# A change to a kernel

A Trainium2 kernel in raw Bass. Each change is traced through the code before it is run; then its result is given, and at the end why.

## The inputs

From the reference program:

~~~python
kernel_name = 'mk_gnn_resnorm_d2_gnn_r32_2594b8'
~~~

The reference program's inputs, by name, type and shape:

~~~text
x: float32 [3125, 16]
src: int32 [103125]
dst: int32 [103125]
edge_attr_13: float32 [103125, 13]
L0_gnn_W1: float32 [16, 16]
L0_gnn_b1: float32 [16]
L0_gnn_W2: float32 [16, 16]
L0_gnn_b2: float32 [16]
L1_gnn_fnet_w1: float32 [13, 32]
L1_gnn_fnet_b1: float32 [32]
L1_gnn_fnet_w2: float32 [32, 256]
L1_gnn_fnet_b2: float32 [256]
L1_gnn_gru_w_ih: float32 [48, 16]
L1_gnn_gru_w_hh: float32 [48, 16]
L1_gnn_gru_b_ih: float32 [48]
L1_gnn_gru_b_hh: float32 [48]
~~~

## The kernel

This version passes the check below. Parts that the changes do not touch are left out, as marked.

~~~python
import concourse.bass as bass
from concourse import mybir
from contextlib import ExitStack
NODES, FEAT, EDGES, EDGE_FEAT, HIDDEN = 3125, 16, 103125, 13, 32
P = 125
NT = NODES // P
TILES = EDGES // P
CH = 11
CHUNKS = TILES // CH
POOL_T = 5
PE_T = CH - POOL_T
KEYS = 5
EC = PE_T * P
WIN = 8
SLOTS = CH * WIN
SPAN = 64
BLK = 456
BLOCKS = 7
ACCW = BLK * BLOCKS
BASE, TURN = 32, 64
GATES = 3 * FEAT
CW = CH * HIDDEN
XW = CH * WIN * FEAT
QUADS = 17
DEG, GCN1, GCN2, GRU1, GRU2 = range(5)
def gnn_kernel(nc, x_in, src_in, src_flat, keys_in, dst_in, first_in, edge_t, w1_in, b1_in, gw1_in, gb1_in, gw2_in, gb2_in,
               w2_in, b2_in, wih_t, whh_t, bih_in, bhh_in, ident_in, iota_in, slot_in, out):
    f32, i32, bf16, f16 = mybir.dt.float32, mybir.dt.int32, mybir.dt.bfloat16, mybir.dt.float16
    ALU, ACT, AX = mybir.AluOpType, mybir.ActivationFunctionType, mybir.AxisListType
    ds = bass.ds
    ctx = ExitStack()
    with ctx:
        def sb(name, shape, dt=f32):
            return ctx.enter_context(nc.sbuf_tensor(name, shape, dt))
        def sem(name):
            return ctx.enter_context(nc.semaphore(name))
        src_i = sb("src_i", [P, TILES], i32)
# ... lines 38 to 44 left out
        iota = sb("iota", [P, BLK])
# ... lines 46 to 56 left out
        gw_self = [sb(f"gw_self{k}", [TURN + FEAT, FEAT])[TURN:TURN + FEAT, :] for k in range(2)]
        bih = sb("bih", [P, GATES])
        bhh = sb("bhh", [P, GATES])
        keys = sb("keys", [P, KEYS])
        low_hot = sb("low_hot", [P, TILES, KEYS], bf16)
        idx = [sb(f"idx{s}", [P, POOL_T], i32) for s in range(4)]
        xsrc = [sb(f"xsrc{s}", [P, CH, FEAT]) for s in range(4)]
        key_row = [sb(f"key_row{s}", [P, EC], f16) for s in range(4)]
        key_hot = [sb(f"key_hot{s}", [P, KEYS * EC + 128 - P], bf16) for s in range(2)]
        window = [sb(f"window{s}", [P, SLOTS]) for s in range(2)]
        hidden_ring = [sb(f"hidden_ring{s}", [P, CW]) for s in range(2)]
        sums_sb = [sb(f"sums_sb{s}", [128, CW]) for s in range(2)]
        xsum_sb = [sb(f"xsum_sb{s}", [FEAT, SLOTS]) for s in range(2)]
        slots_sb = [sb(f"slots_sb{s}", [SLOTS, FEAT]) for s in range(2)]
        place = [sb(f"place{s}", [SLOTS, SPAN]) for s in range(2)]
        dst_i = hidden[:, 6 * TILES:7 * TILES].bitcast(i32)
        low_f, key_f, key_p = (hidden[:, k * TILES:(k + 1) * TILES] for k in (2, 3, 4))
# ... lines 74 to 85 left out
        x0 = sb("x0", [P, NT, FEAT])
        x1 = sb("x1", [P, NT, FEAT])
        table = sb("table", [P, NT, FEAT])
        parts = sb("parts", [P, 3, NT, FEAT], bf16)
        picked = sb("picked", [P, PE_T, KEYS, FEAT])
        y = sb("y", [P, NT, FEAT])
        z = sb("z", [P, NT, FEAT])
        dinv = sb("dinv", [P, NT, 1])
# ... lines 94 to 100 left out
        g_x = sb("g_x", [P, FEAT])
        g_hidden = hidden_ring[1][:, 0:HIDDEN]
        g_hidden_t = hidden_ring[0][0:HIDDEN, 0:P]
        g_prod = picked[:, :, :, :].rearrange("p j b f -> p (j b) f")[:, 0:FEAT, :]
        g_msg = sb("g_msg", [P, FEAT])
        bank = [ctx.enter_context(nc.psum_tensor(f"bank{i}", [128, 512], f32)) for i in range(8)]
        sum_bank, slot_bank, place_bank, mlp_bank = bank[0:2], bank[2:4], bank[4:6], bank[7]
        def pick_bank(ph, s):
            return bank[6] if ph == GCN1 else bank[6 + s]
        tables = [None] + [nc.dram_tensor(f"table_dram{k}", [NODES, FEAT], f32).ap() for k in range(1, 5)]
        keys_dram = nc.dram_tensor("keys_dram", [P, TILES], f16).ap()
        keys_flat = keys_dram.rearrange("(o p) t -> o (p t)", o=1)
# ... lines 113 to 122 left out
        idx_ready = sem("idx_ready")
        gather_turn = sem("gather_turn")
        load_turn = sem("load_turn")
        gathered = [None] + [[sem(f"gathered{k}_{s}") for s in range(4)] for k in range(1, 5)]
        keys_made = sem("keys_made")
        keys_stored = sem("keys_stored")
        key_row_in = [sem(f"key_row_in{s}") for s in range(4)]
        key_hot_ready = sem("key_hot_ready")
        parts_ready = sem("parts_ready")
        pick_done = sem("pick_done")
        picked_low = sem("picked_low")
        xsrc_ready = sem("xsrc_ready")
# ... lines 135 to 140 left out
        slots_copied = sem("slots_copied")
        placed = sem("placed")
        added = sem("added")
# ... lines 144 to 157 left out
        table_ready = sem("table_ready")
        table_stored = sem("table_stored")
# ... lines 160 to 172 left out
        N_CONSTS = 23
        SLOT_USES = [len(range(r, CHUNKS, 4)) for r in range(4)]
        ROOTS = (DEG, GCN2, GRU2)
        def steps(eng, step):
            for c in range(4):
                step(c, c % 2, c % 4, c // 4 + 1)
            with eng.Fori(0, QUADS) as i:
                for k in range(4, 8):
                    step(i * 4 + k, k % 2, k % 4, i + (k // 4 + 1))
            for c in (72, 73, 74):
                step(c, c % 2, c % 4, c // 4 + 1)
        def later(c, n):
            return not isinstance(c, int) or c >= n
        def within(c, ahead):
            return not isinstance(c, int) or c + ahead < CHUNKS
        def acc_view(t):
            return acc[:, 0:NODES].rearrange("f (p t) -> f t p", t=NT)[:, t, :]
        block = ctx.enter_context(nc.Block())
        @block.sync
        def _(sp):
# ... lines 193 to 209 left out
            for to, what in loads:
                sp.dma_start(to, what).then_inc(consts_in, 16)
            sp.wait_ge(keys_made, 1)
            sp.dma_start(keys_dram, key_f16).then_inc(keys_stored, 16)
            sp.wait_ge(keys_stored, 16)
            def load_keys(ph, c, r):
                if later(c, 4):
                    sp.wait_ge(key_hot_ready, c + ((ph - GCN1) * CHUNKS - 3))
                    sp.sem_inc(load_turn, 1)
                sp.dma_start(key_row[r][:, :], keys_flat[:, ds(c * (CH * P) + POOL_T * P, EC)].to_broadcast([P, EC])
                             ).then_inc(key_row_in[r], 16)
            def load_edges(c, s):
                if later(c, 2):
                    sp.wait_ge(mlp_done, c - 1)
                    sp.sem_inc(load_turn, 1)
                sp.dma_start(edges_sb[s][0:EDGE_FEAT, :], edge_t[:, ds(c * (CH * P), CH * P)]).then_inc(edges_in[s], 16)
            sp.wait_ge(flag_ready, 1)
            general = sp.value_load(flag_i[0:1, 0:1], min_val=0, max_val=1)
            for k in range(1, 5):
                sp.wait_ge(table_ready, k)
                sp.dma_start(tables[k].rearrange("(p t) f -> p t f", t=NT), table[:, :, :]).then_inc(table_stored, 16)
                def step(c, s, r, n):
                    if within(c, 2):
                        load_keys(k, c + 2, (r + 2) % 4)
                    if k == GCN1:
                        load_edges(c, s)
# ... lines 236 to 248 left out
        def _(pool):
            pool.wait_ge(flag_ready, 1)
            general = pool.value_load(flag_i[0:1, 0:1], min_val=0, max_val=1)
            for ph in range(GCN1, GRU2 + 1):
                pool.wait_ge(table_stored, 16 * ph)
                with pool.If(general < 1):
                    def gather(c, s, r, n):
                        pool.wait_ge(idx_ready, c + (1 + (ph - 1) * CHUNKS))
                        if later(c, 4):
                            pool.wait_ge(summed, c + (ph * CHUNKS - 3))
                        pool.sem_inc(gather_turn, 1)
                        for j in range(POOL_T):
                            pool.indirect_dma_start(
                                out=xsrc[r][:, j, :], out_offset=None, in_=tables[ph],
                                in_offset=bass.IndirectOffsetOnAxis(ap=idx[r][:, j:j + 1], axis=0)
                            ).then_inc(gathered[ph][r], 16)
                    steps(pool, gather)
                with pool.Else():
# ... lines 267 to 275 left out
        def _(act):
# ... lines 277 to 279 left out
            def relu_hidden(c, s, r, n):
                act.wait_ge(mlp_done, c + 1)
                nc.scalar.activation(hidden[:, ds(c * CW, CW)], mlp_bank[0:P, 0:CW], ACT.Relu).then_inc(hidden_ready, 1)
            def copy_hidden(ph, c, s):
                if later(c, 2):
                    act.wait_ge(summed, c + (ph * CHUNKS - 1))
                nc.scalar.activation(hidden_ring[s][:, :], hidden[:, ds(c * CW, CW)], ACT.Copy).then_inc(hidden_copied, 1)
            def copy_window(ph, c, s):
                if later(c, 2):
                    act.wait_ge(summed, c + (ph * CHUNKS - 1))
                nc.scalar.activation(window[s][:, :].rearrange("p (j n) -> p j n", n=WIN), onehot[:, ds(c * CH, CH), :], ACT.Copy
                                     ).then_inc(window_copied, 1)
            def copy_sums(ph, c, s):
                act.wait_ge(summed, c + (1 + ph * CHUNKS))
                if later(c, 2):
                    act.wait_ge(slotted, c + (ph * CHUNKS - 1))
                if ph >= GRU1:
                    nc.scalar.activation(sums_sb[s][:, :], sum_bank[s][:, 0:CW], ACT.Copy)
                nc.scalar.activation(xsum_sb[s][:, :], sum_bank[s][0:FEAT, CW:CW + SLOTS], ACT.Copy).then_inc(xsum_copied, 1)
            def copy_slots(ph, c, s):
                act.wait_ge(slotted, c + (1 + ph * CHUNKS))
                if later(c, 2):
                    act.wait_ge(placed, c + (ph * CHUNKS - 1))
                nc.scalar.activation(slots_sb[s][:, :], slot_bank[s][0:SLOTS, 0:FEAT], ACT.Copy).then_inc(slots_copied, 1)
            for ph in range(DEG, GRU2 + 1):
                if ph == GRU1:
                    act.wait_ge(hidden_ready, CHUNKS)
# ... lines 307 to 313 left out
                    def step(c, s, r, n):
                        if ph == GCN1:
                            relu_hidden(c, s, r, n)
                        if ph > DEG:
                            copy_window(ph, c, s)
                        if ph >= GRU1:
                            copy_hidden(ph, c, s)
                        copy_sums(ph, c, s)
                        if later(c, 1):
                            copy_slots(ph, c - 1, 1 - s)
# ... lines 324 to 342 left out
        def _(dve):
            chained = [0]
            def link(ins):
                chained[0] += 1
                ins.then_inc(v_step, 1)
                dve.wait_ge(v_step, chained[0])
            for free in (g_blocks, g_added, g_transposed, g_prod_ready):
                dve.sem_inc(free, 1)
            nc.vector.memset(ones[:, :], 1.0)
            nc.vector.memset(ones_half[:, :], 1.0)
            for s in range(2):
                nc.vector.memset(key_hot[s][:, KEYS * EC:], 0.0)
            link(nc.vector.memset(first_f[:, :], 1.0))
            dve.wait_ge(ints_in, 80)
            nc.vector.tensor_copy(first_f[0:CH, :], first_i[:, :])
            nc.vector.tensor_copy(dst_f[:, :], dst_i).then_inc(dst_ready, 1)
            dve.wait_ge(dst_ready, 1)
            dve.wait_ge(consts_in, 16 * (N_CONSTS + 1))
            for src, twice in ((low_f.bitcast(i32), key_f), (src_i[:, :], key_p)):
                link(nc.vector.tensor_copy(twice, src))
                link(nc.vector.tensor_scalar(twice, twice, -2.0, 1.0 / KEYS, ALU.add, ALU.mult))
                link(nc.vector.tensor_scalar(twice, twice, 12582912.0, None, ALU.add))
                link(nc.vector.tensor_scalar(twice, twice, -12582912.0, None, ALU.add))
            nc.vector.tensor_copy(key_f16, key_f).then_inc(keys_made, 1)
            link(nc.vector.tensor_copy(low_f, src_i[:, :]))
            link(nc.vector.scalar_tensor_tensor(low_f, key_p, -float(KEYS), low_f, ALU.mult, ALU.add))
            link(nc.vector.tensor_tensor(low_hot[:, :, :], low_f.rearrange("p (t o) -> p t o", o=1).to_broadcast([P, TILES, KEYS]),
                                         iota[:, 0:KEYS].rearrange("p (o w) -> p o w", o=1).to_broadcast([P, TILES, KEYS]),
                                         ALU.is_equal))
            dve.wait_ge(bases_ready, 1)
            half = 35 * CH
            rel = hidden[:, 0:TILES]
# ... lines 375 to 399 left out
            general = dve.value_load(flag_i[0:1, 0:1], min_val=0, max_val=1)
            def window_first(c):
                return dve.value_load(first_dst[0:1, ds(c * CH, 1)], min_val=0, max_val=NODES - 1)
            def add_placed(ph, c, s, first):
                dve.wait_ge(placed, c + (1 + ph * CHUNKS))
                if later(c, 1):
                    dve.wait_ge(added, c + ph * CHUNKS)
                nodes = acc[:, ds(first, SPAN)]
                nc.vector.tensor_tensor(nodes, nodes, place_bank[s][0:FEAT, 0:SPAN], ALU.add).then_inc(added, 1)
            def take_idx(ph, c, r, n):
                if later(c, 4):
                    dve.wait_ge(gathered[ph][r], (n - 1) * (16 * POOL_T))
                nc.vector.tensor_copy(idx[r][:, :], src_i[:, ds(c * CH, POOL_T)]).then_inc(idx_ready, 1)
            def make_key_hot(ph, c, s, r, n):
                dve.wait_ge(key_row_in[r], (n + (ph - GCN1) * SLOT_USES[r]) * 16)
                if later(c, 2):
                    dve.wait_ge(pick_done, c + ((ph - GCN1) * CHUNKS - 1))
                for a in range(KEYS):
                    last = nc.vector.tensor_scalar(key_hot[s][:, a * EC:(a + 1) * EC], key_row[r][:, :], keys[:, a:a + 1], None, ALU.is_equal)
                last.then_inc(key_hot_ready, 1)
            def pick_low(ph, c, s, r):
                dve.wait_ge(pick_done, c + (1 + (ph - GCN1) * CHUNKS))
                if later(c, 4):
                    dve.wait_ge(summed, c + (ph * CHUNKS - 3))
                if later(c, 1):
                    dve.wait_ge(xsrc_ready, c + (ph - GCN1) * CHUNKS)
                nc.vector.tensor_tensor(
                    picked[:, :, :, :].rearrange("p j b f -> p (j b) f"),
                    pick_bank(ph, s)[0:P, 0:PE_T * KEYS * FEAT].rearrange("p (m f) -> p m f", f=FEAT),
                    low_hot[:, ds(c * CH + POOL_T, PE_T), :].rearrange("p j (b o) -> p (j b) o", o=1)
                    .to_broadcast([P, PE_T * KEYS, FEAT]), ALU.mult).then_inc(picked_low, 1)
                dve.wait_ge(picked_low, c + (1 + (ph - GCN1) * CHUNKS))
                nc.vector.tensor_reduce(xsrc[r][:, POOL_T:CH, :], picked[:, :, :, :].rearrange("p j b f -> p j f b"),
                                        AX.X, ALU.add).then_inc(xsrc_ready, 1)
            def split_table():
                link(nc.vector.tensor_copy(parts[:, 0, :, :], table[:, :, :]))
                link(nc.vector.tensor_tensor(z[:, :, :], table[:, :, :], parts[:, 0, :, :], ALU.subtract))
                link(nc.vector.tensor_copy(parts[:, 1, :, :], z[:, :, :]))
                link(nc.vector.tensor_tensor(z[:, :, :], z[:, :, :], parts[:, 1, :, :], ALU.subtract))
                nc.vector.tensor_copy(parts[:, 2, :, :], z[:, :, :]).then_inc(parts_ready, 1)
            def make_place(ph, c, s):
                if later(c, 2):
                    dve.wait_ge(placed, c + (ph * CHUNKS - 1))
                nc.vector.tensor_scalar(place[s][:, :], iota[0:SLOTS, 0:SPAN], slot_node[:, ds(c, 1)], None,
                                        ALU.is_equal).then_inc(place_ready, 1)
            def widen(ph, c, s, r, n):
                dve.wait_ge(gathered[ph][r], n * (16 * POOL_T))
                if ph >= GRU1:
                    dve.wait_ge(xsrc_ready, c + (1 + (ph - GCN1) * CHUNKS))
                    if later(c, 2):
                        dve.wait_ge(summed, c + (ph * CHUNKS - 1))
                    nc.vector.tensor_tensor(
                        xwin[s].rearrange("p (j n i) -> p j n i", n=WIN, i=FEAT),
                        xsrc[r][:, :, :].rearrange("p j (o i) -> p j o i", o=1).to_broadcast([P, CH, WIN, FEAT]),
                        onehot[:, ds(c * CH, CH), :].rearrange("p j (n o) -> p j n o", o=1).to_broadcast([P, CH, WIN, FEAT]),
                        ALU.mult).then_inc(xwin_ready, 1)
            def normalise(to, turn):
                link(nc.vector.tensor_reduce(stat[:, :, :], y[:, :, :], AX.X, ALU.add))
                link(nc.vector.tensor_scalar(stat[:, :, :], stat[:, :, :], 1.0 / FEAT, None, ALU.mult))
                link(nc.vector.tensor_tensor(y[:, :, :], y[:, :, :], stat[:, :, :].to_broadcast([P, NT, FEAT]), ALU.subtract))
                link(nc.vector.tensor_tensor(z[:, :, :], y[:, :, :], y[:, :, :], ALU.mult))
                link(nc.vector.tensor_reduce(var[:, :, :], z[:, :, :], AX.X, ALU.add))
                nc.vector.tensor_scalar(var[:, :, :], var[:, :, :], 1.0 / FEAT, 1e-5, ALU.mult, ALU.add).then_inc(sqrt_in, 1)
                dve.wait_ge(sqrt_out, turn)
                link(nc.vector.reciprocal(var[:, :, :], var[:, :, :]))
                return nc.vector.tensor_tensor(to, y[:, :, :], var[:, :, :].to_broadcast([P, NT, FEAT]), ALU.mult)
            for ph in range(DEG, GRU2 + 1):
                link(nc.vector.memset(acc[:, :], 0.0))
                with dve.If(general < 1):
                    def step(c, s, r, n):
                        if ph > DEG and within(c, 2):
                            make_key_hot(ph, c + 2, s, (r + 2) % 4, n + (r + 2) // 4)
                        if later(c, 2):
                            first = window_first(c - 2)
                        if ph > DEG:
                            if within(c, 3):
                                take_idx(ph, c + 3, (r + 3) % 4, n + (r + 3) // 4)
                            widen(ph, c, s, r, n)
                        make_place(ph, c, s)
                        if later(c, 2):
                            add_placed(ph, c - 2, s, first)
                        if ph > DEG and within(c, 1):
                            pick_low(ph, c + 1, 1 - s, (r + 1) % 4)
                    if ph > DEG:
# ... lines 484 to 486 left out
                        make_key_hot(ph, 1, 1, 1, 1)
                        pick_low(ph, 0, 0, 0)
                    steps(dve, step)
                    for c in (73, 74):
                        add_placed(ph, c, c % 2, window_first(c))
                    dve.wait_ge(added, (ph + 1) * CHUNKS)
                with dve.Else():
                    if ph == GCN1:
                        dve.wait_ge(mlp_done, CHUNKS)
                    with dve.Fori(0, TILES) as t:
# ... lines 497 to 509 left out
                        if ph >= GRU1:
# ... lines 511 to 514 left out
                            dve.wait_ge(g_prod_ready, t + (2 + (ph - GRU1) * TILES))
                            nc.vector.tensor_reduce(g_msg[:, :], g_prod.rearrange("p i o -> p o i"), AX.X, ALU.add).then_inc(g_msg_ready, 1)
                        dve.wait_ge(g_blocks, t + (2 + ph * TILES))
                        dve.wait_ge(g_added, t + (1 + ph * TILES))
                        for b in range(BLOCKS):
                            part = acc[:, b * BLK:(b + 1) * BLK]
                            last = nc.vector.tensor_tensor(part, part, bank[b][0:FEAT, 0:BLK], ALU.add)
                        last.then_inc(g_added, 1)
                    dve.wait_ge(g_added, 1 + (ph + 1) * TILES)
                dve.nop().then_inc(node_free, 1)
                dve.wait_ge(node_sums, ph + 1)
                if ph == DEG:
                    count = bank[7][0:P, 0:NT * FEAT].rearrange("p (t f) -> p t f", f=FEAT)[:, :, 0:1]
                    nc.vector.tensor_scalar(stat[:, :, :], count, 1.0, None, ALU.max)
                    nc.vector.tensor_scalar(var[:, :, :], count, 1.0, None, ALU.add).then_inc(sqrt_in, 1)
                    dve.wait_ge(sqrt_out, 1)
                    link(nc.vector.reciprocal(dinv[:, :, :], var[:, :, :]))
                    link(nc.vector.reciprocal(inv_deg[:, :, :], stat[:, :, :]))
                    link(nc.vector.memset(scratch[0:EDGE_FEAT + 1, 0:2 * CH * P], 1.0))
                    nc.vector.tensor_tensor(table[:, :, :], x0[:, :, :], dinv[:, :, :].to_broadcast([P, NT, FEAT]),
                                            ALU.mult).then_inc(table_ready, 1)
                    dve.wait_ge(table_ready, 1)
                    split_table()
                elif ph <= GCN2:
                    edges_part, self_part = (bank[b][0:P, 0:NT * FEAT].rearrange("p (t f) -> p t f", f=FEAT) for b in (7, 6))
                    link(nc.vector.tensor_copy(y[:, :, :], edges_part))
                    link(nc.vector.tensor_tensor(y[:, :, :], y[:, :, :], self_part, ALU.add))
                    link(nc.vector.tensor_tensor(y[:, :, :], y[:, :, :], dinv[:, :, :].to_broadcast([P, NT, FEAT]), ALU.mult))
                    link(nc.vector.tensor_tensor(y[:, :, :], y[:, :, :], gb[ph - GCN1][:, :].rearrange("p (o f) -> p o f", o=1)
                                                 .to_broadcast([P, NT, FEAT]), ALU.add))
                    dve.wait_ge(table_stored, 16 * ph)
                    dve.wait_ge(table_turned, ph)
                    if ph == GCN1:
                        link(nc.vector.tensor_scalar(y[:, :, :], y[:, :, :], 0.0, None, ALU.max))
                        nc.vector.tensor_tensor(table[:, :, :], y[:, :, :], dinv[:, :, :].to_broadcast([P, NT, FEAT]),
                                                ALU.mult).then_inc(table_ready, 1)
                    else:
                        link(nc.vector.tensor_tensor(y[:, :, :], y[:, :, :], x0[:, :, :], ALU.add))
                        link(normalise(x1[:, :, :], 2))
                        nc.vector.tensor_copy(table[:, :, :], x1[:, :, :]).then_inc(table_ready, 1)
                    dve.wait_ge(table_ready, ph + 1)
                    split_table()
                else:
                    def wide3(ap, w):
                        return ap.to_broadcast([P, NT, w])
                    def bias(ap, w):
                        return ap.rearrange("p (o g) -> p o g", o=1).to_broadcast([P, NT, w])
# ... lines 562 to 578 left out
                    if ph == GRU1:
                        dve.wait_ge(table_stored, 16 * ph)
                        dve.wait_ge(table_turned, ph)
                        nc.vector.tensor_copy(table[:, :, :], y[:, :, :]).then_inc(table_ready, 1)
                        dve.wait_ge(table_ready, ph + 1)
                        split_table()
                    else:
                        link(nc.vector.tensor_tensor(y[:, :, :], y[:, :, :], x1[:, :, :], ALU.add))
                        link(normalise(z[:, :, :], 3))
                        nc.vector.tensor_copy(y[:, :, :], z[:, :, :]).then_inc(out_ready, 1)
        @block.tensor
        def _(pe):
# ... lines 591 to 602 left out
            def edge_mlp(c, s, r, n):
                pe.wait_ge(edges_in[s], (n * 2 - 1 + r // 2) * 16)
                if later(c, 1):
                    pe.wait_ge(hidden_ready, c)
                for j in range(CH):
                    last = mm(mlp_bank[0:P, j * HIDDEN:(j + 1) * HIDDEN], edges_sb[s][:, j * P:(j + 1) * P],
                              w1b1[:, :], start=True, stop=True)
                last.then_inc(mlp_done, 1)
            def pick(ph, c, s):
                pe.wait_ge(key_hot_ready, c + (1 + (ph - GCN1) * CHUNKS))
                behind = 1 if ph == GCN1 else 2
                if later(c, behind):
                    pe.wait_ge(picked_low, c + ((ph - GCN1) * CHUNKS + 1 - behind))
                for j in range(PE_T):
                    to = pick_bank(ph, s)[:, j * KEYS * FEAT:(j + 1) * KEYS * FEAT]
                    for a in range(KEYS):
                        for k in range(3):
                            last = mm(to, key_hot[s][:, a * EC + j * P:a * EC + j * P + 128], parts[:, k, a * KEYS:(a + 1) * KEYS, :],
                                      start=(a == 0 and k == 0), stop=(a == KEYS - 1 and k == 2))
                last.then_inc(pick_done, 1)
            def window_sums(ph, c, s, r, n):
                if later(c, 2):
                    pe.wait_ge(xsum_copied, c + (ph * CHUNKS - 1))
                if ph == DEG:
                    mm(sum_bank[s][0:FEAT, CW:CW + SLOTS], ones_half[:, :], onehot[:, ds(c * CH, CH), :],
                       start=True, stop=True).then_inc(summed, 1)
                    return
                pe.wait_ge(gathered[ph][r], n * (16 * POOL_T))
                pe.wait_ge(window_copied, c + (1 + (ph - GCN1) * CHUNKS))
                pe.wait_ge(xsrc_ready, c + (1 + (ph - GCN1) * CHUNKS))
                if ph >= GRU1:
                    pe.wait_ge(xwin_ready, c + (1 + (ph - GRU1) * CHUNKS))
                    pe.wait_ge(hidden_copied, c + (1 + (ph - GRU1) * CHUNKS))
                for j in range(CH):
                    if ph >= GRU1:
                        win = xwin[s][:, j * 128:(j + 1) * 128].rearrange("p (n i) -> p n i", i=FEAT)
                        for q in range(4):
                            mm(sum_bank[s][q * 32:(q + 1) * 32, j * 32:(j + 1) * 32],
                               hidden_ring[s][:, j * HIDDEN:(j + 1) * HIDDEN], win[:, :, q * 4:(q + 1) * 4],
                               start=True, stop=True, tile_position=(0, 32 * q))
                    last = mm(sum_bank[s][0:FEAT, CW + j * WIN:CW + (j + 1) * WIN], xsrc[r][:, j, :],
                              window[s][:, j * WIN:(j + 1) * WIN], start=True, stop=True)
                last.then_inc(summed, 1)
            def slot_sums(ph, c, s):
                pe.wait_ge(xsum_copied, c + (1 + ph * CHUNKS))
                if later(c, 2):
                    pe.wait_ge(slots_copied, c + (ph * CHUNKS - 1))
                to = slot_bank[s][0:SLOTS, 0:FEAT]
                if ph >= GRU1:
                    part = sums_sb[s][:, :].rearrange("p (m r) -> p r m", r=4)
                    for r in range(4):
                        mm(to, part[:, r, :], w2q[:, r, :], start=(r == 0), stop=False)
                    mm(to, xsum_sb[s][:, :], b2m[:, :], start=False, stop=True).then_inc(slotted, 1)
                else:
                    mm(to, xsum_sb[s][:, :], ident[0:FEAT, 0:FEAT], start=True, stop=True).then_inc(slotted, 1)
            def place_slots(ph, c, s):
                pe.wait_ge(slots_copied, c + (1 + ph * CHUNKS))
                pe.wait_ge(place_ready, c + (1 + ph * CHUNKS))
                if later(c, 2):
                    pe.wait_ge(added, c + (ph * CHUNKS - 1))
                mm(place_bank[s][0:FEAT, 0:SPAN], slots_sb[s][:, :], place[s][:, :], start=True, stop=True).then_inc(placed, 1)
            for ph in range(DEG, GRU2 + 1):
                if ph > DEG:
                    pe.wait_ge(table_ready, ph)
                    for t in range(NT):
                        last = mm(bank[t // 4][0:FEAT, (t % 4) * P:(t % 4 + 1) * P], table[:, t, :], ident[:, :],
                                  start=True, stop=True)
                    last.then_inc(table_turned, 1)
                    pe.wait_ge(table_t_ready, ph)
                with pe.If(general < 1):
                    def step(c, s, r, n):
                        if later(c, 2):
                            place_slots(ph, c - 2, s)
                        if later(c, 1):
                            slot_sums(ph, c - 1, 1 - s)
                        if ph > DEG and within(c, 1):
                            pick(ph, c + 1, 1 - s)
                        if ph == GCN1:
                            edge_mlp(c, s, r, n)
                        window_sums(ph, c, s, r, n)
                    if ph == GRU1:
                        pe.wait_ge(hidden_ready, CHUNKS)
                    if ph > DEG:
                        pe.wait_ge(parts_ready, ph)
                        pick(ph, 0, 0)
                    steps(pe, step)
# ... lines 689 to 732 left out
def kernel(**inputs):
# ... lines 734 to 736 left out
    def flat(name, shape):
        return np.ascontiguousarray(np.asarray(inputs[name]).reshape(shape))
    def turned(name, shape):
        return np.ascontiguousarray(np.asarray(inputs[name]).reshape(shape).T)
    slot_matrix = np.concatenate([np.kron(np.eye(CH), np.ones((1, WIN))), np.tile(np.arange(WIN), (1, CH))])
    slot_matrix[0] -= 1
    arrays = {
        "x": flat("x", (NODES, FEAT)),
        "src": turned("src", (TILES, P)), "src_flat": flat("src", (P, TILES)),
        "keys": np.arange(P * KEYS, dtype=np.float32).reshape(P, KEYS), "dst": turned("dst", (TILES, P)),
        "first": np.ascontiguousarray(np.asarray(inputs["dst"])[::P].reshape(CHUNKS, CH).T),
        "edge_t": turned("edge_attr_13", (EDGES, EDGE_FEAT)),
        "w1": flat("L1_gnn_fnet_w1", (EDGE_FEAT, HIDDEN)), "b1": flat("L1_gnn_fnet_b1", (1, HIDDEN)),
# ... lines 750 to 755 left out
        "iota": np.tile(np.arange(BLK, dtype=np.float32), (P, 1)),
# ... lines 757 to 759 left out
    args = [nc.dram_tensor(f"in_{n}", a.shape, mybir.dt.from_np(a.dtype), kind="ExternalInput").ap()
            for n, a in arrays.items()]
    out = nc.dram_tensor("out", (NODES, FEAT), mybir.dt.float32, kind="ExternalOutput").ap()
# ... lines 763 to 766 left out
~~~

## The check

Each version is built for the chip and then run in the instruction-level simulator with its race detector on. The run must end, and the outputs must be finite and agree with the reference within bounds. A version can fail by a data race, a semaphore race, a deadlock, NaN or inf, wrong values, a read of memory that it has not written, or a refusal by the build. The simulator fills memory that was never written with NaN and refuses most reads of bytes that still belong to an earlier tile. The race detector takes semaphore waits and drains, with what follows from them, as order. Queue order serves between TensorE's matmuls and transposes, except in the row-tile case below; on another engine it does not order a compute instruction's write after an earlier compute instruction's read, whatever the distance. It also counts as data races, when nothing orders them, two engines on one PSUM bank and 32-partition quadrant, reads included; two matmuls from different row tiles of one tiling mode into one bank and quadrant; and two Pool instructions in which different Q7 cores both read or both write the same 16 partitions, the cores being counted from each operand's start partition. A wait on an engine's compute instruction covers its earlier compute instructions. Most reads of SBUF or PSUM bytes last written under another tensor's name are refused, padding included.

## Change 1, to the kernel above

~~~diff
--- before.py
+++ after.py
@@ -7,10 +7,13 @@
 TILES = EDGES // P
 CH = 11
 CHUNKS = TILES // CH
-POOL_T = 5
-PE_T = CH - POOL_T
-KEYS = 5
-EC = PE_T * P
+POOL_T = (0, 6, 5, 6, 6)
+PE_MAX = CH - min(POOL_T[1:])
+POOL_MAX = max(POOL_T)
+KEYS, LOWS = 2, 13
+HELD = KEYS * LOWS
+ROWS = -(-NODES // HELD)
+EC = PE_MAX * P
 WIN = 8
 SLOTS = CH * WIN
 SPAN = 64
@@ -57,12 +60,12 @@
         gw_self = [sb(f"gw_self{k}", [TURN + FEAT, FEAT])[TURN:TURN + FEAT, :] for k in range(2)]
         bih = sb("bih", [P, GATES])
         bhh = sb("bhh", [P, GATES])
-        keys = sb("keys", [P, KEYS])
-        low_hot = sb("low_hot", [P, TILES, KEYS], bf16)
-        idx = [sb(f"idx{s}", [P, POOL_T], i32) for s in range(4)]
+        keys = sb("keys", [ROWS, KEYS])
+        low_hot = sb("low_hot", [P, CHUNKS * PE_MAX, LOWS], bf16)
+        idx = [sb(f"idx{s}", [P, POOL_MAX], i32) for s in range(4)]
         xsrc = [sb(f"xsrc{s}", [P, CH, FEAT]) for s in range(4)]
-        key_row = [sb(f"key_row{s}", [P, EC], f16) for s in range(4)]
-        key_hot = [sb(f"key_hot{s}", [P, KEYS * EC + 128 - P], bf16) for s in range(2)]
+        key_row = [sb(f"key_row{s}", [ROWS, EC], f16) for s in range(4)]
+        key_hot = [sb(f"key_hot{s}", [ROWS, KEYS * EC + 128 - P], bf16) for s in range(2)]
         window = [sb(f"window{s}", [P, SLOTS]) for s in range(2)]
         hidden_ring = [sb(f"hidden_ring{s}", [P, CW]) for s in range(2)]
         sums_sb = [sb(f"sums_sb{s}", [128, CW]) for s in range(2)]
@@ -86,8 +89,9 @@
         x0 = sb("x0", [P, NT, FEAT])
         x1 = sb("x1", [P, NT, FEAT])
         table = sb("table", [P, NT, FEAT])
-        parts = sb("parts", [P, 3, NT, FEAT], bf16)
-        picked = sb("picked", [P, PE_T, KEYS, FEAT])
+        parts = sb("parts", [ROWS, 3, HELD * FEAT], bf16)
+        picked = sb("picked", [P, PE_MAX * LOWS, FEAT])
+        held, left = (picked[0:ROWS, k * HELD:(k + 1) * HELD, :].rearrange("p t f -> p (t f)") for k in range(2))
         y = sb("y", [P, NT, FEAT])
         z = sb("z", [P, NT, FEAT])
         dinv = sb("dinv", [P, NT, 1])
@@ -101,12 +105,10 @@
         g_x = sb("g_x", [P, FEAT])
         g_hidden = hidden_ring[1][:, 0:HIDDEN]
         g_hidden_t = hidden_ring[0][0:HIDDEN, 0:P]
-        g_prod = picked[:, :, :, :].rearrange("p j b f -> p (j b) f")[:, 0:FEAT, :]
+        g_prod = picked[:, 0:FEAT, :]
         g_msg = sb("g_msg", [P, FEAT])
         bank = [ctx.enter_context(nc.psum_tensor(f"bank{i}", [128, 512], f32)) for i in range(8)]
-        sum_bank, slot_bank, place_bank, mlp_bank = bank[0:2], bank[2:4], bank[4:6], bank[7]
-        def pick_bank(ph, s):
-            return bank[6] if ph == GCN1 else bank[6 + s]
+        sum_bank, slot_bank, place_bank, pick_bank, mlp_bank = bank[0:2], bank[2], bank[3], bank[4:7], bank[7]
         tables = [None] + [nc.dram_tensor(f"table_dram{k}", [NODES, FEAT], f32).ap() for k in range(1, 5)]
         keys_dram = nc.dram_tensor("keys_dram", [P, TILES], f16).ap()
         keys_flat = keys_dram.rearrange("(o p) t -> o (p t)", o=1)
@@ -128,6 +130,7 @@
         keys_stored = sem("keys_stored")
         key_row_in = [sem(f"key_row_in{s}") for s in range(4)]
         key_hot_ready = sem("key_hot_ready")
+        held_in = sem("held_in")
         parts_ready = sem("parts_ready")
         pick_done = sem("pick_done")
         picked_low = sem("picked_low")
@@ -216,7 +219,8 @@
                 if later(c, 4):
                     sp.wait_ge(key_hot_ready, c + ((ph - GCN1) * CHUNKS - 3))
                     sp.sem_inc(load_turn, 1)
-                sp.dma_start(key_row[r][:, :], keys_flat[:, ds(c * (CH * P) + POOL_T * P, EC)].to_broadcast([P, EC])
+                w = (CH - POOL_T[ph]) * P
+                sp.dma_start(key_row[r][:, 0:w], keys_flat[:, ds(c * (CH * P) + POOL_T[ph] * P, w)].to_broadcast([ROWS, w])
                              ).then_inc(key_row_in[r], 16)
             def load_edges(c, s):
                 if later(c, 2):
@@ -228,6 +232,13 @@
             for k in range(1, 5):
                 sp.wait_ge(table_ready, k)
                 sp.dma_start(tables[k].rearrange("(p t) f -> p t f", t=NT), table[:, :, :]).then_inc(table_stored, 16)
+                sp.wait_ge(table_stored, 16 * k)
+                whole = ROWS - 1
+                sp.dma_start(held[0:whole, :], tables[k][0:whole * HELD, :].rearrange("(p t) f -> p (t f)", t=HELD)
+                             ).then_inc(held_in, 16)
+                rest = (NODES - whole * HELD) * FEAT
+                sp.dma_start(held[whole:ROWS, 0:rest], tables[k][whole * HELD:NODES, :].rearrange("(o t) f -> o (t f)", o=1)
+                             ).then_inc(held_in, 16)
                 def step(c, s, r, n):
                     if within(c, 2):
                         load_keys(k, c + 2, (r + 2) % 4)
@@ -257,7 +268,7 @@
                         if later(c, 4):
                             pool.wait_ge(summed, c + (ph * CHUNKS - 3))
                         pool.sem_inc(gather_turn, 1)
-                        for j in range(POOL_T):
+                        for j in range(POOL_T[ph]):
                             pool.indirect_dma_start(
                                 out=xsrc[r][:, j, :], out_offset=None, in_=tables[ph],
                                 in_offset=bass.IndirectOffsetOnAxis(ap=idx[r][:, j:j + 1], axis=0)
@@ -300,7 +311,7 @@
                 act.wait_ge(slotted, c + (1 + ph * CHUNKS))
                 if later(c, 2):
                     act.wait_ge(placed, c + (ph * CHUNKS - 1))
-                nc.scalar.activation(slots_sb[s][:, :], slot_bank[s][0:SLOTS, 0:FEAT], ACT.Copy).then_inc(slots_copied, 1)
+                nc.scalar.activation(slots_sb[s][:, :], slot_bank[0:SLOTS, 0:FEAT], ACT.Copy).then_inc(slots_copied, 1)
             for ph in range(DEG, GRU2 + 1):
                 if ph == GRU1:
                     act.wait_ge(hidden_ready, CHUNKS)
@@ -360,15 +371,19 @@
             dve.wait_ge(consts_in, 16 * (N_CONSTS + 1))
             for src, twice in ((low_f.bitcast(i32), key_f), (src_i[:, :], key_p)):
                 link(nc.vector.tensor_copy(twice, src))
-                link(nc.vector.tensor_scalar(twice, twice, -2.0, 1.0 / KEYS, ALU.add, ALU.mult))
+                link(nc.vector.tensor_scalar(twice, twice, -float(LOWS // 2), 1.0 / LOWS, ALU.add, ALU.mult))
                 link(nc.vector.tensor_scalar(twice, twice, 12582912.0, None, ALU.add))
                 link(nc.vector.tensor_scalar(twice, twice, -12582912.0, None, ALU.add))
             nc.vector.tensor_copy(key_f16, key_f).then_inc(keys_made, 1)
             link(nc.vector.tensor_copy(low_f, src_i[:, :]))
-            link(nc.vector.scalar_tensor_tensor(low_f, key_p, -float(KEYS), low_f, ALU.mult, ALU.add))
-            link(nc.vector.tensor_tensor(low_hot[:, :, :], low_f.rearrange("p (t o) -> p t o", o=1).to_broadcast([P, TILES, KEYS]),
-                                         iota[:, 0:KEYS].rearrange("p (o w) -> p o w", o=1).to_broadcast([P, TILES, KEYS]),
-                                         ALU.is_equal))
+            link(nc.vector.scalar_tensor_tensor(low_f, key_p, -float(LOWS), low_f, ALU.mult, ALU.add))
+            lows = low_f.rearrange("p (c j) -> p c j", j=CH)
+            for j in range(PE_MAX):
+                at = low_hot[:, :, :].rearrange("p (c j) w -> p c j w", j=PE_MAX)[:, :, j, :]
+                of = lows[:, :, CH - PE_MAX + j:CH - PE_MAX + j + 1].to_broadcast([P, CHUNKS, LOWS])
+                last = nc.vector.tensor_tensor(at, of, iota[:, 0:LOWS].rearrange("p (o w) -> p o w", o=1)
+                                               .to_broadcast([P, CHUNKS, LOWS]), ALU.is_equal)
+            link(last)
             dve.wait_ge(bases_ready, 1)
             half = 35 * CH
             rel = hidden[:, 0:TILES]
@@ -405,17 +420,18 @@
                 if later(c, 1):
                     dve.wait_ge(added, c + ph * CHUNKS)
                 nodes = acc[:, ds(first, SPAN)]
-                nc.vector.tensor_tensor(nodes, nodes, place_bank[s][0:FEAT, 0:SPAN], ALU.add).then_inc(added, 1)
+                nc.vector.tensor_tensor(nodes, nodes, place_bank[0:FEAT, 0:SPAN], ALU.add).then_inc(added, 1)
             def take_idx(ph, c, r, n):
                 if later(c, 4):
-                    dve.wait_ge(gathered[ph][r], (n - 1) * (16 * POOL_T))
-                nc.vector.tensor_copy(idx[r][:, :], src_i[:, ds(c * CH, POOL_T)]).then_inc(idx_ready, 1)
+                    dve.wait_ge(gathered[ph][r], (n - 1) * (16 * POOL_T[ph]))
+                nc.vector.tensor_copy(idx[r][:, 0:POOL_T[ph]], src_i[:, ds(c * CH, POOL_T[ph])]).then_inc(idx_ready, 1)
             def make_key_hot(ph, c, s, r, n):
                 dve.wait_ge(key_row_in[r], (n + (ph - GCN1) * SLOT_USES[r]) * 16)
                 if later(c, 2):
                     dve.wait_ge(pick_done, c + ((ph - GCN1) * CHUNKS - 1))
+                w = (CH - POOL_T[ph]) * P
                 for a in range(KEYS):
-                    last = nc.vector.tensor_scalar(key_hot[s][:, a * EC:(a + 1) * EC], key_row[r][:, :], keys[:, a:a + 1], None, ALU.is_equal)
+                    last = nc.vector.tensor_scalar(key_hot[s][:, a * EC:a * EC + w], key_row[r][:, 0:w], keys[:, a:a + 1], None, ALU.is_equal)
                 last.then_inc(key_hot_ready, 1)
             def pick_low(ph, c, s, r):
                 dve.wait_ge(pick_done, c + (1 + (ph - GCN1) * CHUNKS))
@@ -423,27 +439,32 @@
                     dve.wait_ge(summed, c + (ph * CHUNKS - 3))
                 if later(c, 1):
                     dve.wait_ge(xsrc_ready, c + (ph - GCN1) * CHUNKS)
-                nc.vector.tensor_tensor(
-                    picked[:, :, :, :].rearrange("p j b f -> p (j b) f"),
-                    pick_bank(ph, s)[0:P, 0:PE_T * KEYS * FEAT].rearrange("p (m f) -> p m f", f=FEAT),
-                    low_hot[:, ds(c * CH + POOL_T, PE_T), :].rearrange("p j (b o) -> p (j b) o", o=1)
-                    .to_broadcast([P, PE_T * KEYS, FEAT]), ALU.mult).then_inc(picked_low, 1)
+                mine = CH - POOL_T[ph]
+                for j in range(0, mine, 2):
+                    m = min(2, mine - j) * LOWS
+                    low = low_hot[:, ds(c * PE_MAX + (PE_MAX - mine + j), m // LOWS), :]
+                    last = nc.vector.tensor_tensor(
+                        picked[:, j * LOWS:j * LOWS + m, :], pick_bank[j // 2][0:P, 0:m * FEAT].rearrange("p (m f) -> p m f", f=FEAT),
+                        low.rearrange("p j (b o) -> p (j b) o", o=1).to_broadcast([P, m, FEAT]), ALU.mult)
+                last.then_inc(picked_low, 1)
                 dve.wait_ge(picked_low, c + (1 + (ph - GCN1) * CHUNKS))
-                nc.vector.tensor_reduce(xsrc[r][:, POOL_T:CH, :], picked[:, :, :, :].rearrange("p j b f -> p j f b"),
+                nc.vector.tensor_reduce(xsrc[r][:, POOL_T[ph]:CH, :],
+                                        picked[:, 0:mine * LOWS, :].rearrange("p (j b) f -> p j f b", b=LOWS),
                                         AX.X, ALU.add).then_inc(xsrc_ready, 1)
-            def split_table():
-                link(nc.vector.tensor_copy(parts[:, 0, :, :], table[:, :, :]))
-                link(nc.vector.tensor_tensor(z[:, :, :], table[:, :, :], parts[:, 0, :, :], ALU.subtract))
-                link(nc.vector.tensor_copy(parts[:, 1, :, :], z[:, :, :]))
-                link(nc.vector.tensor_tensor(z[:, :, :], z[:, :, :], parts[:, 1, :, :], ALU.subtract))
-                nc.vector.tensor_copy(parts[:, 2, :, :], z[:, :, :]).then_inc(parts_ready, 1)
+            def split_table(ph):
+                dve.wait_ge(held_in, 32 * ph)
+                link(nc.vector.tensor_copy(parts[:, 0, :], held))
+                link(nc.vector.tensor_tensor(left, held, parts[:, 0, :], ALU.subtract))
+                link(nc.vector.tensor_copy(parts[:, 1, :], left))
+                link(nc.vector.tensor_tensor(left, left, parts[:, 1, :], ALU.subtract))
+                nc.vector.tensor_copy(parts[:, 2, :], left).then_inc(parts_ready, 1)
             def make_place(ph, c, s):
                 if later(c, 2):
                     dve.wait_ge(placed, c + (ph * CHUNKS - 1))
                 nc.vector.tensor_scalar(place[s][:, :], iota[0:SLOTS, 0:SPAN], slot_node[:, ds(c, 1)], None,
                                         ALU.is_equal).then_inc(place_ready, 1)
             def widen(ph, c, s, r, n):
-                dve.wait_ge(gathered[ph][r], n * (16 * POOL_T))
+                dve.wait_ge(gathered[ph][r], n * (16 * POOL_T[ph]))
                 if ph >= GRU1:
                     dve.wait_ge(xsrc_ready, c + (1 + (ph - GCN1) * CHUNKS))
                     if later(c, 2):
@@ -464,20 +485,21 @@
                 link(nc.vector.reciprocal(var[:, :, :], var[:, :, :]))
                 return nc.vector.tensor_tensor(to, y[:, :, :], var[:, :, :].to_broadcast([P, NT, FEAT]), ALU.mult)
             for ph in range(DEG, GRU2 + 1):
+                if ph > DEG:
+                    split_table(ph)
                 link(nc.vector.memset(acc[:, :], 0.0))
                 with dve.If(general < 1):
                     def step(c, s, r, n):
                         if ph > DEG and within(c, 2):
                             make_key_hot(ph, c + 2, s, (r + 2) % 4, n + (r + 2) // 4)
-                        if later(c, 2):
-                            first = window_first(c - 2)
+                        if later(c, 3):
+                            add_placed(ph, c - 3, 1 - s, window_first(c - 3))
                         if ph > DEG:
                             if within(c, 3):
                                 take_idx(ph, c + 3, (r + 3) % 4, n + (r + 3) // 4)
                             widen(ph, c, s, r, n)
-                        make_place(ph, c, s)
-                        if later(c, 2):
-                            add_placed(ph, c - 2, s, first)
+                        if later(c, 1):
+                            make_place(ph, c - 1, 1 - s)
                         if ph > DEG and within(c, 1):
                             pick_low(ph, c + 1, 1 - s, (r + 1) % 4)
                     if ph > DEG:
@@ -487,7 +509,8 @@
                         make_key_hot(ph, 1, 1, 1, 1)
                         pick_low(ph, 0, 0, 0)
                     steps(dve, step)
-                    for c in (73, 74):
+                    make_place(ph, 74, 0)
+                    for c in (72, 73, 74):
                         add_placed(ph, c, c % 2, window_first(c))
                     dve.wait_ge(added, (ph + 1) * CHUNKS)
                 with dve.Else():
@@ -521,6 +544,8 @@
                             last = nc.vector.tensor_tensor(part, part, bank[b][0:FEAT, 0:BLK], ALU.add)
                         last.then_inc(g_added, 1)
                     dve.wait_ge(g_added, 1 + (ph + 1) * TILES)
+                if ph < GRU2:
+                    link(nc.vector.memset(held, 0.0))
                 dve.nop().then_inc(node_free, 1)
                 dve.wait_ge(node_sums, ph + 1)
                 if ph == DEG:
@@ -533,8 +558,6 @@
                     link(nc.vector.memset(scratch[0:EDGE_FEAT + 1, 0:2 * CH * P], 1.0))
                     nc.vector.tensor_tensor(table[:, :, :], x0[:, :, :], dinv[:, :, :].to_broadcast([P, NT, FEAT]),
                                             ALU.mult).then_inc(table_ready, 1)
-                    dve.wait_ge(table_ready, 1)
-                    split_table()
                 elif ph <= GCN2:
                     edges_part, self_part = (bank[b][0:P, 0:NT * FEAT].rearrange("p (t f) -> p t f", f=FEAT) for b in (7, 6))
                     link(nc.vector.tensor_copy(y[:, :, :], edges_part))
@@ -552,8 +575,6 @@
                         link(nc.vector.tensor_tensor(y[:, :, :], y[:, :, :], x0[:, :, :], ALU.add))
                         link(normalise(x1[:, :, :], 2))
                         nc.vector.tensor_copy(table[:, :, :], x1[:, :, :]).then_inc(table_ready, 1)
-                    dve.wait_ge(table_ready, ph + 1)
-                    split_table()
                 else:
                     def wide3(ap, w):
                         return ap.to_broadcast([P, NT, w])
@@ -580,8 +601,6 @@
                         dve.wait_ge(table_stored, 16 * ph)
                         dve.wait_ge(table_turned, ph)
                         nc.vector.tensor_copy(table[:, :, :], y[:, :, :]).then_inc(table_ready, 1)
-                        dve.wait_ge(table_ready, ph + 1)
-                        split_table()
                     else:
                         link(nc.vector.tensor_tensor(y[:, :, :], y[:, :, :], x1[:, :, :], ALU.add))
                         link(normalise(z[:, :, :], 3))
@@ -610,14 +629,13 @@
                 last.then_inc(mlp_done, 1)
             def pick(ph, c, s):
                 pe.wait_ge(key_hot_ready, c + (1 + (ph - GCN1) * CHUNKS))
-                behind = 1 if ph == GCN1 else 2
-                if later(c, behind):
-                    pe.wait_ge(picked_low, c + ((ph - GCN1) * CHUNKS + 1 - behind))
-                for j in range(PE_T):
-                    to = pick_bank(ph, s)[:, j * KEYS * FEAT:(j + 1) * KEYS * FEAT]
+                if later(c, 1):
+                    pe.wait_ge(picked_low, c + (ph - GCN1) * CHUNKS)
+                for j in range(CH - POOL_T[ph]):
+                    to = pick_bank[j // 2][:, (j % 2) * LOWS * FEAT:(j % 2 + 1) * LOWS * FEAT]
                     for a in range(KEYS):
                         for k in range(3):
-                            last = mm(to, key_hot[s][:, a * EC + j * P:a * EC + j * P + 128], parts[:, k, a * KEYS:(a + 1) * KEYS, :],
+                            last = mm(to, key_hot[s][:, a * EC + j * P:a * EC + j * P + 128], parts[:, k, a * LOWS * FEAT:(a + 1) * LOWS * FEAT],
                                       start=(a == 0 and k == 0), stop=(a == KEYS - 1 and k == 2))
                 last.then_inc(pick_done, 1)
             def window_sums(ph, c, s, r, n):
@@ -627,7 +645,7 @@
                     mm(sum_bank[s][0:FEAT, CW:CW + SLOTS], ones_half[:, :], onehot[:, ds(c * CH, CH), :],
                        start=True, stop=True).then_inc(summed, 1)
                     return
-                pe.wait_ge(gathered[ph][r], n * (16 * POOL_T))
+                pe.wait_ge(gathered[ph][r], n * (16 * POOL_T[ph]))
                 pe.wait_ge(window_copied, c + (1 + (ph - GCN1) * CHUNKS))
                 pe.wait_ge(xsrc_ready, c + (1 + (ph - GCN1) * CHUNKS))
                 if ph >= GRU1:
@@ -645,9 +663,9 @@
                 last.then_inc(summed, 1)
             def slot_sums(ph, c, s):
                 pe.wait_ge(xsum_copied, c + (1 + ph * CHUNKS))
-                if later(c, 2):
-                    pe.wait_ge(slots_copied, c + (ph * CHUNKS - 1))
-                to = slot_bank[s][0:SLOTS, 0:FEAT]
+                if later(c, 1):
+                    pe.wait_ge(slots_copied, c + ph * CHUNKS)
+                to = slot_bank[0:SLOTS, 0:FEAT]
                 if ph >= GRU1:
                     part = sums_sb[s][:, :].rearrange("p (m r) -> p r m", r=4)
                     for r in range(4):
@@ -658,9 +676,9 @@
             def place_slots(ph, c, s):
                 pe.wait_ge(slots_copied, c + (1 + ph * CHUNKS))
                 pe.wait_ge(place_ready, c + (1 + ph * CHUNKS))
-                if later(c, 2):
-                    pe.wait_ge(added, c + (ph * CHUNKS - 1))
-                mm(place_bank[s][0:FEAT, 0:SPAN], slots_sb[s][:, :], place[s][:, :], start=True, stop=True).then_inc(placed, 1)
+                if later(c, 1):
+                    pe.wait_ge(added, c + ph * CHUNKS)
+                mm(place_bank[0:FEAT, 0:SPAN], slots_sb[s][:, :], place[s][:, :], start=True, stop=True).then_inc(placed, 1)
             for ph in range(DEG, GRU2 + 1):
                 if ph > DEG:
                     pe.wait_ge(table_ready, ph)
@@ -671,15 +689,15 @@
                     pe.wait_ge(table_t_ready, ph)
                 with pe.If(general < 1):
                     def step(c, s, r, n):
-                        if later(c, 2):
-                            place_slots(ph, c - 2, s)
-                        if later(c, 1):
-                            slot_sums(ph, c - 1, 1 - s)
                         if ph > DEG and within(c, 1):
                             pick(ph, c + 1, 1 - s)
                         if ph == GCN1:
                             edge_mlp(c, s, r, n)
                         window_sums(ph, c, s, r, n)
+                        if later(c, 1):
+                            slot_sums(ph, c - 1, 1 - s)
+                        if later(c, 2):
+                            place_slots(ph, c - 2, s)
                     if ph == GRU1:
                         pe.wait_ge(hidden_ready, CHUNKS)
                     if ph > DEG:
@@ -743,7 +761,7 @@
     arrays = {
         "x": flat("x", (NODES, FEAT)),
         "src": turned("src", (TILES, P)), "src_flat": flat("src", (P, TILES)),
-        "keys": np.arange(P * KEYS, dtype=np.float32).reshape(P, KEYS), "dst": turned("dst", (TILES, P)),
+        "keys": np.arange(ROWS * KEYS, dtype=np.float32).reshape(ROWS, KEYS), "dst": turned("dst", (TILES, P)),
         "first": np.ascontiguousarray(np.asarray(inputs["dst"])[::P].reshape(CHUNKS, CH).T),
         "edge_t": turned("edge_attr_13", (EDGES, EDGE_FEAT)),
         "w1": flat("L1_gnn_fnet_w1", (EDGE_FEAT, HIDDEN)), "b1": flat("L1_gnn_fnet_b1", (1, HIDDEN)),
~~~

### Trace

1. The hunks in order.
 - Constants: `POOL_T = (0, 6, 5, 6, 6)` per phase; `PE_MAX` = 6, `POOL_MAX` = 6, `KEYS` 2, `LOWS` 13, `HELD` 26, `ROWS` = ceil(3125/26) = 121, `EC` = 750.
 - Shapes: `keys`, `key_row`, `key_hot` and `parts` get 121 rows; `low_hot` is [125, 450, 13]; `picked` is [125, 78, 16], with views `held` (rows 0:26) and `left` (26:52).
 - Banks: slot = 2, place = 3, pick = 4, 5, 6, mlp = 7.
 - New semaphore `held_in`. sp reloads the table from DRAM into `held`.
 - Key row loads, gathers, `take_idx`, `make_key_hot`, `pick_low` and `pick` take a width that depends on the phase.
 - Preamble: the key rounding uses 13, and `low_hot` is built in six instructions.
 - `split_table` moves to the start of each phase, and `held` is zeroed at the end of a phase.
 - The DVE and PE steps are reordered, with single slot and place banks.
 - The host's `keys` array is resized.

2. Do the keys come out right? With src = 13q + r, (src - 6)/13 = q + (r - 6)/13, whose fraction lies within ±6/13. Adding and removing 12582912 rounds it to q. The largest q is 3124 // 13 = 240. Row p holds keys 2p and 2p+1, so 121 rows reach 241. `parts[:, k, a * LOWS * FEAT:...]` is the 208-column block of table rows 26p + 13a onward. This agrees.

3. `low_hot` for chunk c, j: the source is tile `CH - PE_MAX + j` = 5 + j. `pick_low` starts at `PE_MAX - mine + j`. With mine = 5 that is 1 + j, tile 6 + j, which matches `POOL_T` 6. With mine = 6 it is tile 5 + j, matching 5. `link(last)` waits on the last of the six, and a wait on an engine's compute instruction covers its earlier compute instructions.

4. `held`: who writes it before the first read? In DEG, `link(nc.vector.memset(held, 0.0))` precedes `table_ready` 1. sp waits for that, stores the table, waits `table_stored` 16, and issues two loads: rows 0:120 (3120 nodes) and row 120, columns 0:80 (5 nodes). The remaining 336 columns of row 120 stay zero. `dve.wait_ge(held_in, 32 * ph)` takes the full total of both DMAs, and the next pair starts only after a later `table_ready`. As the Trainium skill's DMA page requires, only the full count is used and the dependent DMA waits for the store's semaphore. Closed.

5. Does `pick_low` overwrite `left` while the last split copy still reads it? That copy increments `parts_ready`; PE waits for it before `pick(ph, 0, 0)`; DVE's `pick_low` waits `pick_done`. Ordered through PE.

6. Bank sizes: two tiles of 208 columns make 416 of 512 fp32, one matmul's output staying in one bank. `pick_bank[j // 2]` with j up to 5 reaches bank 6. `pick` waits `picked_low` c for c ≥ 1, so PE and DVE do not share these banks at once. The table turn used banks 0 to 6, but `pick` follows `table_t_ready` and `parts_ready`. Closed.

7. Does the single place bank deadlock? At middle step c = 10, PE runs pick 11, sums 10, slots 9, place 8. Place 8 needs `added` 8, that is adds 0..7; DVE's add 7 is in its step 10 and needs place 7, in PE step 9. Place 7 needs `make_place` 7 (DVE step 8) and add 6 (DVE step 9). DVE step 10's `pick_low(11)` needs pick 11, early in PE step 10. At the tail DVE makes place 74, waiting `placed` 73 (place 72, PE step 74), then adds 72, 73, 74. The PE tail lies in lines left out; the printed order gives no cycle.

8. Now `key_hot`, whose width depends on the phase. The writer is `w = (CH - POOL_T[ph]) * P`, then `key_hot[s][:, a * EC:a * EC + w]`. In GCN1 `POOL_T[1]` = 6, so w = 625: columns 0:625 for a = 0 and 750:1375 for a = 1. The other printed writer is `memset(key_hot[s][:, KEYS * EC:], 0.0)`, columns 1500:1503.

9. The reader is `key_hot[s][:, a * EC + j * P:a * EC + j * P + 128]`: 128 columns, three beyond the tile. Before the change every tile's overhang fell on the next tile, the next key's block, or the zeroed pad at the end. In GCN1 now, j runs 0..4. For j = 3 the read is 375:503, all written. For j = 4, a = 0 it is 500:628; columns 625, 626, 627 lie past the written 625 and before 750. For a = 1 it is 1250:1378; 1375:1378 is likewise unwritten.

10. Could these columns have been written earlier? GCN1 is the first phase to make `key_hot`; DEG makes none. The full width 750 is written only in GCN2, where `POOL_T[2]` = 5. There j = 5, a = 0 reads 625:753, into the next key's block, and a = 1 reads 1375:1503, ending in the zeroed pad. GRU1 and GRU2 would find GCN2's finite leftovers at 625:628. So only GCN1 meets virgin bytes, and on its very first chunk, in both buffers. The left-out lines show no alias into `key_hot`, and the printed preamble clears only the pad.

11. Does the spill matter if only output partitions 125..127 are affected? `pick_low` reads `[0:P]`, so the values might never reach the output. Yet the matmul's stationary operand still includes never-written bytes, which the simulator holds as NaN. The access itself is a read of unwritten memory.

12. The rest, briefly: `xsrc` is filled by 0:6 gathered and 6:11 picked; `gathered` counts 16·6 per use in GCN1, the same on both sides. `idx[r][:, 0:6]` is written before the gather reads it. `keys` and `key_row` have 121 partitions on both sides.

13. Forecast: the fault of steps 8 to 10 is certain on every schedule, at `pick(GCN1, 0, 0)`, tile j = 4. It should be met as a read of never-written memory; NaN in the pick bank's partitions 125..127 is the same fault under a second name. No earlier failure was found.

Verdict before the run: it reads memory that it has not written, or goes out of bounds (chance of passing: 5 in 100).

### Result

The version read memory that it had not written, or went out of bounds.

~~~text
RuntimeError: Attempt to read data for sbuf tensor key_hot0 (id: 46) accessed memory that's partially uninitialized
~~~

## Trying a fix

Step 9 finds it: the message's `key_hot0` is `key_hot[0]`, read at `pick(GCN1, 0, 0)`, j = 4. Columns 625:628 and 1375:1378 were never written, which makes the operand partially uninitialized. Both buffers need defined spill columns before GCN1; clearing them whole in the preamble supplies that.

~~~diff
--- before.py
+++ after.py
@@ -363,5 +363,5 @@
             nc.vector.memset(ones_half[:, :], 1.0)
             for s in range(2):
-                nc.vector.memset(key_hot[s][:, KEYS * EC:], 0.0)
+                nc.vector.memset(key_hot[s][:, :], 0.0)
             link(nc.vector.memset(first_f[:, :], 1.0))
             dve.wait_ge(ints_in, 80)
~~~

Every column of both buffers is now written before GCN1. The linked `first_f` memset follows the clears, so its wait orders them before `make_key_hot`, and `key_hot_ready` carries that order to PE. No space, count or semaphore changes. The spill reaches only output partitions 125 to 127, which `pick_low` does not read. The remaining risk is a second fault hidden in the reordered tail or in the new `held` reload; the printed waits show none. Chance of passing: 84 in 100.

The patched version passed the check.

The pass confirms that the missing writes were the fault, and that the reordered steps, single slot and place banks and `held` reload meet no further objection in the simulator; the patched version was not run on a chip. The patch removes the unwritten read without adding a wait or giving up any part of the change. It changes no result that the kernel uses, so all that it does is quiet the check. Clearing only 625:628, 1375:1378 and the pad was not tried.

## Why change 1 failed

The rule that decides is the simulator's: an operand is read whole, so each of the 128 stationary columns must have been written, whether or not its result is used. Before the change every tile's overhang fell on the next tile, the next key's block or the zeroed pad.

On a chip (not run) the three extra stationary columns feed only output partitions 125 to 127, which `pick_low` drops by reading `[0:P]`, so only the checker objects.

The trace in hindsight. The forecast was right, and by the real cause. Steps 8 to 10 decided it. The exact tile, j = 4, comes from the code; the message does not name it. The pass of the patched version supports, for the simulator, what steps 4 to 7 concluded about the `held` reload, the split copy, the pick banks and the single place bank. Step 7's PE tail rested on left-out lines, as did step 10's statement that no alias into `key_hot` exists. Step 10 is also wrong to place the fault of both buffers on the very first chunk: chunk 0 reads only `key_hot[0]`, and `key_hot[1]` is first read for chunk 1. The NaN that step 13 names as a second face of the fault has no source in the patched version, whose spill columns hold zeros in GCN1.

To carry over. When a change makes a buffer's written width vary by phase, compare each padded, fixed-width read of the last tile with the columns written before that read, starting with the first phase that uses the buffer; a neighbouring tile that once covered the overhang may be gone.
